# Filler matmuls on TensorE during the start-up of the first batch to hold its clock up

A Trainium2 kernel in raw Bass, reviewed for correctness before it was run.

## The reference

~~~python
import numpy as np
import jax
import jax.numpy as jnp
def _softmax(x, axis=-1):
    return jax.nn.softmax(x, axis=axis)
def _gelu(x):
    return jax.nn.gelu(x, approximate=True)
def _silu(x):
    return jax.nn.silu(x)
def _sigmoid(x):
    return jax.nn.sigmoid(x)
def _layernorm(x, axis=-1, eps=1e-05):
    m = jnp.mean(x, axis=axis, keepdims=True)
    v = jnp.var(x, axis=axis, keepdims=True)
    return (x - m) / jnp.sqrt(v + eps)
def _scatter_add(tgt, idx, src, axis=0):
    return tgt.at[idx].add(src)
def _segment_sum(src, seg, n):
    return jax.ops.segment_sum(src, seg, n)
kernel_name = 'mk_seq_postln_d1_jaxref_r4_67778f'
def setup_inputs(seed: int=0):
    np.random.seed(seed)
    _w = jnp.asarray
    def _L0_attn_setup():
        import math
        import jax, jax.numpy as jnp
        import numpy as np
        B, T, D, H = (4, 512, 256, 16)
        HD = D // H
        def apply_rope(x, base=10000.0):
            _, t, _, dh = x.shape
            half = dh // 2
            inv_freq = 1.0 / base ** (jnp.arange(half, dtype=jnp.float32) / float(half))
            pos = jnp.arange(t, dtype=jnp.float32)
            angles = pos[:, None] * inv_freq[None, :]
            sin = jnp.sin(angles)[None, :, None, :]
            cos = jnp.cos(angles)[None, :, None, :]
            x1 = x[..., :half]
            x2 = x[..., half:2 * half]
            rot1 = x1 * cos - x2 * sin
            rot2 = x1 * sin + x2 * cos
            return jnp.concatenate([rot1, rot2, x[..., 2 * half:]], axis=-1)
        key = jax.random.key(seed)
        k1, k2, k3 = jax.random.split(key, 3)
        x = jax.random.normal(k1, (B, T, D), dtype=jnp.float32)
        Wqkv = jax.random.normal(k2, (D, 3 * D), dtype=jnp.float32) / math.sqrt(D)
        Wo = jax.random.normal(k3, (D, D), dtype=jnp.float32) / math.sqrt(D)
        bo = jnp.zeros((D,), dtype=jnp.float32)
        return {'x': x, 'Wqkv': Wqkv, 'Wo': Wo, 'bo': bo}
    _L0_attn_in = _L0_attn_setup()
    def _L0_ffn_setup():
        import jax, jax.numpy as jnp
        import numpy as np
        B, N, D, H, E = (4, 256, 256, 16, 8)
        DK = D // H
        HID = 4 * D
        EPS = 1e-05
        def _layernorm(x, w, b):
            m = jnp.mean(x, axis=-1, keepdims=True)
            v = jnp.mean(jnp.square(x - m), axis=-1, keepdims=True)
            return (x - m) * jax.lax.rsqrt(v + EPS) * w + b
        def _msa(x, w_qkv, w_proj):
            b, n, d = x.shape
            qkv = (x @ w_qkv).reshape(b, n, 3, H, DK)
            q = qkv[:, :, 0].transpose(0, 2, 1, 3)
            k = qkv[:, :, 1].transpose(0, 2, 1, 3)
            v = qkv[:, :, 2].transpose(0, 2, 1, 3)
            attn = jnp.einsum('bhnd,bhmd->bhnm', q, k) * (1.0 / np.sqrt(DK))
            attn = jax.nn.softmax(attn, axis=-1)
            y = jnp.einsum('bhnm,bhmd->bhnd', attn, v)
            y = y.transpose(0, 2, 1, 3).reshape(b, n, d)
            return y @ w_proj
        def _moe_mlp(x, gate_w, gate_b, w1, w2):
            b, n, d = x.shape
            xf = x.reshape(b * n, d)
            logits = xf @ gate_w + gate_b
            one_hot = jax.nn.one_hot(jnp.argmax(logits, axis=-1), E, dtype=xf.dtype)
            h = jax.nn.gelu(jnp.einsum('td,edh->teh', xf, w1), approximate=True)
            y = jnp.einsum('teh,ehd->ted', h, w2)
            out = jnp.einsum('te,ted->td', one_hot, y)
            return out.reshape(b, n, d)
        key = jax.random.key(seed)
        ks = jax.random.split(key, 8)
        s = 0.02
        return {'x': jax.random.normal(ks[0], (B, N, D), jnp.float32), 'ln1_w': jnp.ones((D,), jnp.float32), 'ln1_b': jnp.zeros((D,), jnp.float32), 'w_qkv': jax.random.normal(ks[1], (D, 3 * D), jnp.float32) * s, 'w_proj': jax.random.normal(ks[2], (D, D), jnp.float32) * s, 'ln2_w': jnp.ones((D,), jnp.float32), 'ln2_b': jnp.zeros((D,), jnp.float32), 'gate_w': jax.random.normal(ks[3], (D, E), jnp.float32) * s, 'gate_b': jnp.zeros((E,), jnp.float32), 'w1': jax.random.normal(ks[4], (E, D, HID), jnp.float32) * s, 'w2': jax.random.normal(ks[5], (E, HID, D), jnp.float32) * s}
    _L0_ffn_in = _L0_ffn_setup()
    _d = {'L0_attn_x': _L0_attn_in['x'], 'L0_attn_Wqkv': _L0_attn_in['Wqkv'], 'L0_attn_Wo': _L0_attn_in['Wo'], 'L0_attn_bo': _L0_attn_in['bo'], 'L0_ffn_ln1_w': _L0_ffn_in['ln1_w'], 'L0_ffn_ln1_b': _L0_ffn_in['ln1_b'], 'L0_ffn_w_qkv': _L0_ffn_in['w_qkv'], 'L0_ffn_w_proj': _L0_ffn_in['w_proj'], 'L0_ffn_ln2_w': _L0_ffn_in['ln2_w'], 'L0_ffn_ln2_b': _L0_ffn_in['ln2_b'], 'L0_ffn_gate_w': _L0_ffn_in['gate_w'], 'L0_ffn_gate_b': _L0_ffn_in['gate_b'], 'L0_ffn_w1': _L0_ffn_in['w1'], 'L0_ffn_w2': _L0_ffn_in['w2']}
    _x0 = _d['L0_attn_x']
    _d['L0_attn_x'] = jax.random.normal(jax.random.fold_in(jax.random.key(seed), 1), (8, 512, 256), dtype=_x0.dtype)
    del _x0
    return _d
def reference(L0_attn_x, L0_attn_Wqkv, L0_attn_Wo, L0_attn_bo, L0_ffn_ln1_w, L0_ffn_ln1_b, L0_ffn_w_qkv, L0_ffn_w_proj, L0_ffn_ln2_w, L0_ffn_ln2_b, L0_ffn_gate_w, L0_ffn_gate_b, L0_ffn_w1, L0_ffn_w2):
    def _L0_attn_ref(x, Wqkv, Wo, bo):
        import math
        import jax, jax.numpy as jnp
        import numpy as np
        B, T, D, H = (4, 512, 256, 16)
        HD = D // H
        def apply_rope(x, base=10000.0):
            _, t, _, dh = x.shape
            half = dh // 2
            inv_freq = 1.0 / base ** (jnp.arange(half, dtype=jnp.float32) / float(half))
            pos = jnp.arange(t, dtype=jnp.float32)
            angles = pos[:, None] * inv_freq[None, :]
            sin = jnp.sin(angles)[None, :, None, :]
            cos = jnp.cos(angles)[None, :, None, :]
            x1 = x[..., :half]
            x2 = x[..., half:2 * half]
            rot1 = x1 * cos - x2 * sin
            rot2 = x1 * sin + x2 * cos
            return jnp.concatenate([rot1, rot2, x[..., 2 * half:]], axis=-1)
        b, t, d = x.shape
        qkv = x @ Wqkv
        q, k, v = jnp.split(qkv, 3, axis=-1)
        q = q.reshape(b, t, H, HD)
        k = k.reshape(b, t, H, HD)
        v = v.reshape(b, t, H, HD)
        q = apply_rope(q)
        k = apply_rope(k)
        q = q / jnp.sqrt(jnp.sum(q * q, axis=-1, keepdims=True) + 1e-06)
        k = k / jnp.sqrt(jnp.sum(k * k, axis=-1, keepdims=True) + 1e-06)
        attn = jnp.einsum('bthd,bshd->bhts', q, k) / math.sqrt(HD)
        attn = jax.nn.softmax(attn, axis=-1)
        out = jnp.einsum('bhts,bshd->bthd', attn, v).reshape(b, t, d)
        return out @ Wo + bo
    def _L0_ffn_ref(x, ln1_w, ln1_b, w_qkv, w_proj, ln2_w, ln2_b, gate_w, gate_b, w1, w2):
        import jax, jax.numpy as jnp
        import numpy as np
        B, N, D, H, E = (4, 256, 256, 16, 8)
        DK = D // H
        HID = 4 * D
        EPS = 1e-05
        def _layernorm(x, w, b):
            m = jnp.mean(x, axis=-1, keepdims=True)
            v = jnp.mean(jnp.square(x - m), axis=-1, keepdims=True)
            return (x - m) * jax.lax.rsqrt(v + EPS) * w + b
        def _msa(x, w_qkv, w_proj):
            b, n, d = x.shape
            qkv = (x @ w_qkv).reshape(b, n, 3, H, DK)
            q = qkv[:, :, 0].transpose(0, 2, 1, 3)
            k = qkv[:, :, 1].transpose(0, 2, 1, 3)
            v = qkv[:, :, 2].transpose(0, 2, 1, 3)
            attn = jnp.einsum('bhnd,bhmd->bhnm', q, k) * (1.0 / np.sqrt(DK))
            attn = jax.nn.softmax(attn, axis=-1)
            y = jnp.einsum('bhnm,bhmd->bhnd', attn, v)
            y = y.transpose(0, 2, 1, 3).reshape(b, n, d)
            return y @ w_proj
        def _moe_mlp(x, gate_w, gate_b, w1, w2):
            b, n, d = x.shape
            xf = x.reshape(b * n, d)
            logits = xf @ gate_w + gate_b
            one_hot = jax.nn.one_hot(jnp.argmax(logits, axis=-1), E, dtype=xf.dtype)
            h = jax.nn.gelu(jnp.einsum('td,edh->teh', xf, w1), approximate=True)
            y = jnp.einsum('teh,ehd->ted', h, w2)
            out = jnp.einsum('te,ted->td', one_hot, y)
            return out.reshape(b, n, d)
        x = x + _msa(_layernorm(x, ln1_w, ln1_b), w_qkv, w_proj)
        x = x + _moe_mlp(_layernorm(x, ln2_w, ln2_b), gate_w, gate_b, w1, w2)
        return x
    x = L0_attn_x
    x = _layernorm(x + _L0_attn_ref(x, L0_attn_Wqkv, L0_attn_Wo, L0_attn_bo), axis=-1)
    x = _layernorm(x + _L0_ffn_ref(x, L0_ffn_ln1_w, L0_ffn_ln1_b, L0_ffn_w_qkv, L0_ffn_w_proj, L0_ffn_ln2_w, L0_ffn_ln2_b, L0_ffn_gate_w, L0_ffn_gate_b, L0_ffn_w1, L0_ffn_w2), axis=-1)
    return x
_drawn_inputs = setup_inputs
def setup_inputs(seed=0):
    import zlib
    import numpy as np
    out = dict(_drawn_inputs(seed))
    spreads = {'L0_attn_bo': (0.0, 0.1),
     'L0_ffn_ln1_w': (1.0, 0.6),
     'L0_ffn_ln1_b': (0.0, 0.8),
     'L0_ffn_ln2_w': (1.0, 0.6),
     'L0_ffn_ln2_b': (0.0, 1.469),
     'L0_ffn_gate_b': (0.0, 0.403)}
    factors = {'L0_ffn_w_qkv': 4.889, 'L0_ffn_w_proj': 5.285}
    for name, (base, spread) in spreads.items():
        noise = np.random.default_rng([zlib.crc32(name.encode()), seed]).standard_normal(out[name].shape)
        drawn = base * np.exp(spread * noise) if base else spread * noise
        out[name] = jnp.asarray(drawn.astype(out[name].dtype))
    for name, factor in factors.items():
        out[name] = (out[name] * factor).astype(out[name].dtype)
    return out
~~~

## The kernel before

This version passed the check below.

Parts that the change does not touch are left out, as marked.

~~~python
from contextlib import ExitStack
import numpy as np
import concourse.bass as bass
from concourse import mybir
FP32 = mybir.dt.float32
BF16 = mybir.dt.bfloat16
I32 = mybir.dt.int32
U32 = mybir.dt.uint32
ALU = mybir.AluOpType
ACT = mybir.ActivationFunctionType
AX = mybir.AxisListType
BATCH, T, D, H = 8, 512, 256, 16
HD = D // H
P = 128
TT = T // P
KD = D // P
HALF = HD // 2
E = 8
HEADS_AT_ONCE = 4
GROUPS = H // HEADS_AT_ONCE
QUADS = GROUPS * TT
CHUNKS = QUADS * HEADS_AT_ONCE
VW = 32
VS = HD + 1
Q_SLOTS = (0, 1, 2, 0, 1, 0)
K_SLOTS = (0, 0, 0, 1, 1, 2)
STACK = HD * len(Q_SLOTS)
ROW_STEP = 2 * len(Q_SLOTS)
NEG = 3
STACK_DMAS = 2 * len(Q_SLOTS)
F = 4 * D
KF = F // P
TILES = BATCH * T // P + E - 1
LOG_P = P.bit_length() - 1
EPS = 1e-5
SCALE = 1.0 / HD ** 0.5
ROOM = BATCH * T
ROW = 2 * D + 1
ROUTE_STEPS = 10
SPLIT_STEPS = 7
MAX_LEAD = 6
ROWS_AHEAD = 6
EARLY = ROWS_AHEAD
LATE = TILES - EARLY
PROBS = 4
LAST_A = BATCH - 1
LAST = 2 * BATCH - 1
STAGES = 2 * BATCH + 2
PROJECTED = (
    dict(qA=(0, 3), qB=(1, 2), kA=(2, 3), kB=(3, 3), sq=(3, 3), aq=(4, 3), nq=(6, 0), sk=(6, 1),
         uq=(7, 1), ak=(7, 2), hq=(7, 2), lq=(8, 0), nk=(8, 2), uk=(9, 2), hk=(9, 3), lk=(10, 1),
         V0=(12, 0), V1=(14, 0)),
    dict(T0=(-2, 2), T1=(-1, 2), qA=(0, 0), qB=(1, 3), mq=(3, 0), kA=(3, 3), kB=(5, 3),
         mk=(7, 0), V0=(8, 3), V1=(10, 3), NG0=(14, 1)))
ATTENDED = (
    dict(TO0=(7, 3), TO1=(11, 3), TO2=(15, 3)),
    dict(NG1=(2, 2), NG2=(6, 0), TO0=(7, 3), NG3=(10, 1), TO1=(11, 0), TO2=(15, 3)))
FINISHED = (
    dict(TO3=(2, 3), TP0=(4, 0), TP1=(6, 3), WO0=(9, 3), WO1=(10, 2), R1=(11, 1), N10=(12, 0),
         N11=(12, 2), R2=(13, 1), N20=(14, 0), N21=(14, 2)),
    dict(TO3=(2, 0), TP0=(3, 2), WO0=(4, 3), TP1=(5, 1), M0=(5, 2), WO1=(7, 0), R2=(7, 1),
         N20=(8, 0), M1=(8, 0), HT0=(9, 3), N21=(10, 0), GT0=(11, 3), HT1=(13, 0), GT1=(13, 3),
         RT=(15, 0)))
PE_LAG = ({}, {})
ACT_LAG = (dict(other=1),
           dict(T1=0, qA=3, qB=3, kA=6, mq=6, kB=5, mk=3, V0=5, V1=6, NG1=0, TP0=2, R2=3,
            HT1=0, other=1))
DVE_LAG = (dict(other=0),
           dict(qA=3, qB=6, kA=6, kB=6, TO0=4, TO1=1, TO2=6, N20=2, N21=3, GT0=3, GT1=2,
            RT=1, M0=5, M1=1, other=0))
POOL_LAG = (dict(other=0), dict(mq=1, other=0))
SP_LAG = (dict(other=0), dict(mk=3, other=0))
COPY_AFTER = (1, 2)
PROJ_BANK = ("T0", "T1", "qA", "qB", "kA", "kB", "nq", "nk", "V0", "V1")
OUT_BANK = ("TO", "TP", "WO", "HT", "GT", "RT", "NG")
PARTS_OF = (("qA", "qB"), ("kA", "kB"))
def second(b):
    return b >= BATCH
def batches(n):
    there = lambda b: b if 0 <= b < 2 * BATCH else None
    return there(n), there(n - 1), there(n - 2)
def tasks(n, q, j, lag):
    now, found = CHUNKS * n + HEADS_AT_ONCE * q + j, []
    for stage in (n - 1, n, n + 1):
        projected, attended, finished = batches(stage)
        for b, places in ((finished, FINISHED), (attended, ATTENDED), (projected, PROJECTED)):
            if b is not None and (b, places) != (LAST, FINISHED):
                late = lag[second(b)]
                found += [(name, b) for name, (quad, chunk) in places[second(b)].items()
                          if CHUNKS * stage + HEADS_AT_ONCE * quad + chunk
                          + late.get(name, late.get("other", 0)) == now]
    return found
class Ring:
    def __init__(self, name, banks, sem):
        self.banks, self.uses = banks, {}
        self.used = [0] * len(banks)
        self.filled = sem(f"{name}_filled")
        self.drained = [sem(f"{name}_drained{i}") for i in range(len(banks))]
    def add(self, b, use, i):
        self.uses[b, use] = (len(self.uses) + 1, i, self.used[i])
        self.used[i] += 1
    def bank(self, b, use):
        return self.banks[self.uses[b, use][1]]
    def drain_sem(self, b, use):
        return self.drained[self.uses[b, use][1]]
    def free(self, b, use):
        _, i, before = self.uses[b, use]
        return self.drained[i], before
    def full(self, b, use):
        return self.filled, self.uses[b, use][0]
    def empty(self, b, use):
        _, i, before = self.uses[b, use]
        return self.drained[i], before + 1
def wait(eng, sem, value):
    if value > 0:
        eng.wait_ge(sem, value)
def program(nc, x, x_t, w_qkv1, w_o1, b_o, ln_t, w_qkv2, w_o2, gate_w, gate_b,
            w1, w2, cos_t, sin_t, head_sum, ident, route_consts, ones_pairs, out):
    ctx = ExitStack()
    with ctx:
        def sb(name, shape, dt=FP32):
            return ctx.enter_context(nc.sbuf_tensor(name, shape, dt))
        sems = {}
        def sem(name):
            if name not in sems:
                sems[name] = ctx.enter_context(nc.semaphore(name))
            return sems[name]
        def dram(name, shape, dt=FP32):
            return nc.dram_tensor(name, shape, dt).ap()
        x1_dram = dram("x1_dram", [BATCH, T, D])
        h1_dram = dram("h1_dram", [BATCH, T, D])
        rows_dram = dram("rows_dram", [E * ROOM + P, ROW])
        out_rows = out.rearrange("b t d -> (b t) d")
        psum = [ctx.enter_context(nc.psum_tensor(f"bank{i}", [P, T], FP32)) for i in range(8)]
        ident_sb = sb("ident_sb", [P, P])
        ident_bf = sb("ident_bf", [P, P], BF16)
        head_sum_sb = sb("head_sum_sb", [P, P])
        cos_sb = sb("cos_sb", [P, T])
        sin_sb = sb("sin_sb", [P, T])
        wqkv_sb = sb("wqkv_sb", [P, 2, KD, 3 * D])
        wo_sb = sb("wo_sb", [P, 2, KD, D])
        rows_sb = sb("rows_sb", [P, D])
        o_space = sb("o_space", [P, 2, D])
        ln_sb = sb("ln_sb", [P, 2, 2, KD])
        gate_w_sb = sb("gate_w_sb", [P, KD, E])
        gate_b_sb = sb("gate_b_sb", [P, E])
        eps_sb = sb("eps_sb", [P, 2])
        logits = sb("logits", [P, TT, E])
        def carve(space, pieces):
            at, got = 0, []
            for dims, shape, dt in pieces:
                n = int(np.prod(list(shape.values()))) * (1 if dt == FP32 else 2) // (
                    1 if dt == FP32 else 4)
                piece = space[:, at:at + n]
                if dt != FP32:
                    piece = piece.bitcast(dt)
                got.append(piece.rearrange(f"p ({dims}) -> p {dims}", **shape))
                at += n
            assert at <= space.shape[1], (at, space.shape)
            return got
        w1_space = sb("w1_space", [P, E * KD * F])
        w2_space = sb("w2_space", [P, E * KF * D])
        work_space = sb("work_space", [P, 8710])
        q_stack, k_stack = carve(w1_space, [("s h t", dict(s=2, h=H, t=T), BF16)] * 2)
        probs, oT, v_aug, onT = carve(w2_space, [
            ("s j t", dict(s=PROBS, j=HEADS_AT_ONCE, t=T), FP32),
            ("a t", dict(a=1, t=T), FP32),
            ("s n", dict(s=2, n=TT * H * VS + VW - VS), FP32),
            ("u t k c", dict(u=2, t=2, k=KD, c=P), FP32)])
        turned_late = [space[:, :].rearrange("p (t k c) -> p t k c", t=2, k=KD)
                       for space in (cos_sb, sin_sb)]
        oT = oT[:, 0, :]
        trig, rest = carve(w2_space[:, (E - 2) * KF * D:], [
# ... lines 174 to 296 left out
        N_FIRST, N_LATER, N_CONST_OPS = 5, 10, 3
        st_banks, mx_banks, pv_bank = psum[0:4], (psum[3], psum[7]), psum[6]
        p_ring = Ring("proj", [psum[i] for i in (4, 0, 1, 2, 3, 5, 6, 7)], sem)
        o_ring = Ring("out", [psum[5], psum[7]], sem)
        mx_ring = Ring("max", mx_banks, sem)
        for n in range(-1, STAGES):
            for q in range(QUADS):
                for j in range(HEADS_AT_ONCE):
                    for name, b in tasks(n, q, j, PE_LAG):
                        if name in PROJ_BANK:
                            p_ring.add(b, name, 0 if b else len(p_ring.uses))
                        elif name[:2] in OUT_BANK:
                            o_ring.add(b, name, len(o_ring.uses) % 2 if n <= LAST_A else 0)
# ... lines 310 to 358 left out
        def stack_copies(eng, b, qk):
            stack, slots = ((q_stack, Q_SLOTS), (k_stack, K_SLOTS))[qk]
            wait(eng, scores, CHUNKS * (b - 1))
            for part in range(3):
                if part == 0 and second(b):
                    eng.wait_ge(high_done, 4 * (b - BATCH) + (2 * qk + 2))
                elif part == 0:
                    eng.wait_ge(p_step, 2 * SPLIT_STEPS * b + (SPLIT_STEPS * qk + 4))
                elif part == 1:
                    eng.wait_ge(mid_done, 2 * b + (qk + 1))
                else:
                    eng.wait_ge(parts_ready, 2 * b + (qk + 1))
                for slot in range(len(slots)):
                    for half in range(2 if slots[slot] == part else 0):
                        eng.dma_start(stack[2 * slot + half:STACK:ROW_STEP, b % 2, :, :],
                                      parts[:, qk, part, half, :]).then_inc(stack_in[qk], 16)
        def load_weights(eng, which, experts, free):
            for f in free:
                eng.wait_ge(*f)
            for e in experts:
                dst, src = ((w1_sb, w1), (w2_sb, w2))[which]
                eng.dma_start(dst[:, e, :, :], src[e].rearrange("(k p) f -> p k f", p=P)
                              ).then_inc(weights_in[which], 16)
        block = ctx.enter_context(nc.Block())
        @block.tensor
        def _(pe):
            pe.wait_ge(w_in, 16 * KD)
            def score(b, c):
                q, j = c // HEADS_AT_ONCE, c % HEADS_AT_ONCE
                g, kt = q // TT, q % TT
                rows = STACK + (NEG if second(b) else 0)
                if c == 0:
                    for arrived in stack_in:
                        pe.wait_ge(arrived, 16 * STACK_DMAS * (b + 1))
                if second(b) and j == 0 and kt == 0:
                    pe.wait_ge(neg_in, 16 * GROUPS * (b - BATCH) + 16 * (g + 1))
                bank, read = st_bank(b, c)
                wait(pe, exps, read)
                nc.tensor.matmul(bank[:, :],
                                 k_stack[0:rows, b % 2, HEADS_AT_ONCE * g + j,
                                         kt * P:(kt + 1) * P],
                                 q_stack[0:rows, b % 2, HEADS_AT_ONCE * g + j, :],
                                 start=True, stop=True).then_inc(scores, 1)
            def pv(b, q):
                if q == 0:
                    pe.wait_ge(*p_ring.empty(b, "V0"))
                    pe.wait_ge(*p_ring.empty(b, "V1"))
                g, kt = q // TT, q % TT
                pe.wait_ge(exps, CHUNKS * b + HEADS_AT_ONCE * (q + 1))
                if kt == 0:
                    wait(pe, oT_ready, GROUPS * b + g)
                for j in range(HEADS_AT_ONCE):
                    at = (kt * H + HEADS_AT_ONCE * g + j) * VS
                    last = nc.tensor.matmul(pv_bank[VW * j:VW * (j + 1), :],
                                            v_aug[:, 1 - b % 2, at:at + VW], probs[:, q % PROBS, j, :],
                                            start=(kt == 0), stop=(kt == TT - 1))
                last.then_inc(pv_done, 1)
            def max_score(b, g, c):
                h, qt = HEADS_AT_ONCE * g + c // TT, c % TT
                if g == 0 and c == 0:
                    for arrived in stack_in:
                        pe.wait_ge(arrived, 16 * STACK_DMAS * (b + 1))
                    if b == BATCH:
                        pe.wait_ge(exps, CHUNKS * LAST_A)
                        pe.wait_ge(o_ring.drained[1], o_used_by_a)
                wait(pe, *mx_ring.free(b, (g, c)))
                nc.tensor.matmul(mx_ring.bank(b, (g, c))[:, :],
                                 q_stack[0:STACK, b % 2, h, qt * P:(qt + 1) * P],
                                 k_stack[0:STACK, b % 2, h, :], start=True, stop=True
                                 ).then_inc(mx_ring.filled, 1)
            def task(name, b):
                kind, u = name[:2], int(name[-1]) if name[-1].isdigit() else 0
                if name in PROJ_BANK:
                    ring = p_ring
                elif kind in OUT_BANK:
                    ring = o_ring
                else:
                    return
                bank = ring.bank(b, name)
                wait(pe, *ring.free(b, name))
                if name in ("T0", "T1"):
                    pe.wait_ge(x_in[b % 2], 16 * (b // 2) + 16)
                    for t in range(TT):
                        last = nc.tensor.transpose(bank[:, t * P:(t + 1) * P],
                                                   x_sb[:, t, u * P:(u + 1) * P], ident_sb[:, :])
                elif name in ("qA", "qB", "kA", "kB"):
                    if name == "qA" and second(b):
                        pe.wait_ge(*ring.empty(b, "T0"))
                        pe.wait_ge(*ring.empty(b, "T1"))
                    elif name == "qA":
                        pe.wait_ge(x_in[b % 2], 16 * (b // 2) + 16)
                    c = ("qA", "qB", "kA", "kB").index(name)
                    for k in range(KD):
                        last = nc.tensor.matmul(bank[:, :],
                                                wqkv_sb[:, second(b), k, c * P:(c + 1) * P],
                                                x_transposed(b)[:, k, :],
                                                start=(k == 0), stop=(k == KD - 1))
                elif name in ("nq", "nk"):
                    if b == 0 and name == "nq":
                        pe.wait_ge(consts_in, 16 * N_FIRST)
                    pe.wait_ge(sq_added, 2 * b + (1 if name == "nq" else 2))
                    last = nc.tensor.matmul(bank[:, :], head_sum_sb[:, :], sq[:, 0, :],
                                            start=True, stop=True)
                elif name in ("V0", "V1"):
                    for j in range(2):
                        tt = 2 * u + j
                        for k in range(KD):
                            last = nc.tensor.matmul(bank[:, j * D:(j + 1) * D],
                                                    x_transposed(b)[:, k, tt * P:(tt + 1) * P],
                                                    wqkv_sb[:, second(b), k, 2 * D:3 * D],
                                                    start=(k == 0), stop=(k == KD - 1))
                elif kind == "TO":
                    pe.wait_ge(oT_ready, GROUPS * b + u + 1)
                    for t in range(TT):
                        last = nc.tensor.transpose(bank[:, t * P:(t + 1) * P],
                                                   oT[:, t * P:(t + 1) * P], ident_sb[:, :])
                elif kind == "NG":
                    pe.wait_ge(neg_ready, GROUPS * (b - BATCH) + (u + 1))
                    rows = bank[0:NEG * HEADS_AT_ONCE, 0:T // 2].bitcast(BF16)
                    for qt in range(TT):
                        last = nc.tensor.transpose(
                            rows[:, qt * P:(qt + 1) * P],
                            neg_parts[:, qt, :, :].rearrange("p a h -> p (a h)"), ident_bf[:, :])
                elif kind == "TP":
                    pe.wait_ge(*ring.empty(b, f"TO{GROUPS - 1}"))
                    for t in range(2):
                        for k in range(KD):
                            at = (2 * t + k) * P
                            last = nc.tensor.transpose(bank[:, at:at + P],
                                                       on[:, 2 * u + t, k * P:(k + 1) * P],
                                                       ident_sb[:, :])
                elif kind == "WO":
                    pe.wait_ge(*ring.empty(b, f"TP{u}"))
                    for t in range(2):
                        for k in range(KD):
                            last = nc.tensor.matmul(bank[:, t * D:(t + 1) * D], turned_of(b, u)[:, t, k, :],
                                                    wo_sb[:, second(b), k, :],
                                                    start=(k == 0), stop=(k == KD - 1))
                elif kind == "HT":
                    pe.wait_ge(hn_ready, TT * b + 2 * u + 2)
                    for t in range(2):
                        for k in range(KD):
                            at = (2 * t + k) * P
                            last = nc.tensor.transpose(bank[:, at:at + P],
                                                       hn[:, 2 * u + t, k * P:(k + 1) * P],
                                                       ident_sb[:, :])
                elif kind == "GT":
                    pe.wait_ge(*ring.empty(b, f"HT{u}"))
                    for t in range(2):
                        for k in range(KD):
                            last = nc.tensor.matmul(bank[:, t * E:(t + 1) * E], turned_of(b, u)[:, t, k, :],
                                                    gate_w_sb[:, k, :],
                                                    start=(k == 0), stop=(k == KD - 1))
                elif name == "RT":
                    pe.wait_ge(one_hot_ready, b - BATCH + 1)
                    for back in range(TT + 1):
                        last = nc.tensor.matmul(
                            bank[:, back * E:(TT + 1) * E],
                            ones_bf[:, :] if back else earlier_bf[:, :],
                            one_hot[:, 0:TT + 1 - back, :].rearrange("p t e -> p (t e)"),
                            start=(back == 0), stop=(back == TT))
                last.then_inc(ring.filled, 1)
            for n in range(-1, STAGES):
                projected, attended, finished = batches(n)
                if n == 1:
                    pe.wait_ge(later_in, 16 * N_LATER)
                    pe.wait_ge(consts_set, N_CONST_OPS)
                    pe.wait_ge(ident_ready, 1)
                    pe.wait_ge(pool_set, 1)
                for q in range(QUADS):
                    largest = max_tiles(n, q)
                    for j in range(HEADS_AT_ONCE):
                        if attended is not None:
                            score(attended, HEADS_AT_ONCE * q + j)
                        for tile in largest[j:j + 1]:
                            max_score(*tile)
                        if j == 1:
                            for b, quad in pv_quad(n, q):
                                pv(b, quad)
                        for name, b in tasks(n, q, j, PE_LAG):
                            task(name, b)
            for c in range(2):
                pe.wait_ge(*mx_ring.empty(LAST, (GROUPS - 1, HEADS_AT_ONCE * TT - 1 - c)))
            pe.wait_ge(early_ready, 1)
            def transpose_in(j):
                pe.wait_ge(rows_arrived[j % ROWS_AHEAD], 16 * (j // ROWS_AHEAD) + 16)
                wait(pe, xsT_ready, KD * j)
                for k in range(KD):
                    last = nc.tensor.transpose(psum[4][:, k * P:(k + 1) * P],
                                               rows_in[:, j % ROWS_AHEAD, k * P:(k + 1) * P],
                                               ident_sb[:, :])
                last.then_inc(xs_T, 1)
            def up(j, halves=(0, 1)):
                pe.wait_ge(xsT_ready, KD * j + KD)
                pe.wait_ge(w1_ready, j + 1)
                for n in halves:
                    wait(pe, gelu_done, 2 * j + (n - 3))
                    for f in range(KF // 2):
                        at = (n * KF // 2 + f) * P
                        for k in range(KD):
                            last = nc.tensor.matmul(
                                psum[2 * (j % 2) + n][:, f * P:(f + 1) * P],
                                w1_tile[j % 2][:, k, at:at + P], xsT[:, j % 2, k, :],
                                start=(k == 0), stop=(k == KD - 1))
                    last.then_inc(up_done, 1)
            def expert_of(j):
                return pe.value_load(tile_expert[0:1, j:j + 1], min_val=0, max_val=E - 1)
            def down(j, e):
                pe.wait_ge(gelu_done, 2 * j + 2)
                wait(pe, sum_done, j - 1)
                for k in range(KF):
                    last = nc.tensor.matmul(
                        psum[5 + j % 2][:, 0:D], hidT[:, j % 2, k, :],
                        w2_sb[:, bass.ds(e, 1), k, :].rearrange("p a d -> p (a d)"),
                        start=(k == 0), stop=(k == KF - 1))
                last.then_inc(down_done, 1)
            transpose_in(0)
            task("TO3", LAST)
            up(0, (0,))
            task("TP0", LAST)
            task("TP1", LAST)
            transpose_in(1)
            up(0, (1,))
            task("WO0", LAST)
            task("WO1", LAST)
            up(1)
            task("HT0", LAST)
            task("HT1", LAST)
            transpose_in(2)
            task("GT0", LAST)
            task("GT1", LAST)
            up(2, (0,))
            task("RT", LAST)
            up(2, (1,))
            pe.wait_ge(weights_in[1], 16 * E)
            down(0, expert_of(0))
            transpose_in(3)
            down(1, expert_of(1))
            for j in range(3, TILES):
                if j - 1 == EARLY:
                    pe.wait_ge(tiles_ready, 1)
                e = expert_of(j - 1)
                up(j)
                if j + 1 < TILES:
                    transpose_in(j + 1)
                down(j - 1, e)
            down(TILES - 1, expert_of(TILES - 1))
        @block.scalar
        def _(act):
            def exp(b, c):
                q, j = c // HEADS_AT_ONCE, c % HEADS_AT_ONCE
                act.wait_ge(scores, CHUNKS * b + (c + 1))
                if j == 0:
                    wait(act, pv_done, QUADS * b + q + 1 - PROBS)
                nc.scalar.activation(probs[:, q % PROBS, j, :], st_bank(b, c)[0][:, :],
                                     ACT.Exp, scale=SCALE).then_inc(exps, 1)
            def group_out(b, g):
                act.wait_ge(pv_done, QUADS * b + TT * (g + 1))
                if g:
                    act.wait_ge(*o_ring.full(b, f"TO{g - 1}"))
                elif b:
                    act.wait_ge(*o_ring.full(b - 1, f"TO{GROUPS - 1}"))
                nc.scalar.activation(oT[:, :], pv_bank[:, :], ACT.Copy).then_inc(oT_ready, 1)
            def task(name, b):
                kind, u = name[:2], int(name[-1]) if name[-1].isdigit() and name not in ("R1", "R2") else 0
                p, o = p_ring, o_ring
                if name in ("T0", "T1") and second(b):
                    act.wait_ge(*p.full(b, name))
                    nc.scalar.activation(xT[:, u, :], p.bank(b, name)[:, :], ACT.Identity,
                                         scale=ln_sb[:, 0, 0, u:u + 1], bias=ln_sb[:, 0, 1, u:u + 1]
                                         ).then_inc(p.drain_sem(b, name), 1)
                elif name in ("qA", "qB", "kA", "kB") and second(b):
                    qk, half = "qk".index(name[0]), "AB".index(name[1])
                    act.wait_ge(*p.full(b, name))
# ... lines 633 to 644 left out
                elif name in ("nq", "nk"):
# ... lines 646 to 648 left out
                    nc.scalar.activation(rs[:, :], p.bank(b, name)[:, :], ACT.Ln,
                                         bias=eps_sb[:, 1:2]).then_inc(p.drain_sem(b, name), 1)
                    act.wait_ge(*p.empty(b, name))
                    nc.scalar.activation(rs[:, :], rs[:, :], ACT.Exp, scale=-0.5
                                         ).then_inc(rs_ready, 1)
                elif name == "lk" and b == 0:
                    stack_copies(act, b, 1)
                elif name in ("mq", "mk"):
                    qk = "qk".index(name[1])
                    for half in PARTS_OF[qk]:
                        act.wait_ge(*p.empty(b, half))
                    nc.scalar.activation(parts[:, qk, 1, :, :], rest[:, qk, :, :], ACT.Copy
                                         ).then_inc(mid_done, 1)
# ... lines 662 to 669 left out
                elif kind == "NG":
                    act.wait_ge(*o.full(b, name))
                    wait(act, neg_in, 16 * GROUPS * (b - BATCH) + 16 * u)
                    nc.scalar.activation(neg_T[:, :],
                                         o.bank(b, name)[0:NEG * HEADS_AT_ONCE, 0:T // 2]
                                         .bitcast(BF16), ACT.Copy
                                         ).then_inc(o.drain_sem(b, name), 1)
                    act.wait_ge(*o.empty(b, name))
                    act.dma_start(q_stack[STACK:STACK + NEG, b % 2,
                                          HEADS_AT_ONCE * u:HEADS_AT_ONCE * (u + 1), :],
                                  neg_T[:, :]).then_inc(neg_in, 16)
                elif kind in ("TP", "HT"):
# ... lines 682 to 686 left out
                    if kind == "TP":
                        if b == BATCH:
                            act.wait_ge(*p.empty(LAST_A, "kB"))
                        nc.scalar.activation(turned_of(b, u).rearrange("p t k c -> p (t k c)"),
                                             o.bank(b, name)[:, :], ACT.Copy
# ... lines 692 to 717 left out
            def load_x(b):
                if b > BATCH:
                    act.wait_ge(*p_ring.full(b - 1, "T1"))
                elif b > 1:
                    act.wait_ge(*p_ring.full(b - 2, "V1"))
                if second(b):
                    for stored in h_out:
# ... lines 725 to 729 left out
            def load_residual(b):
                if b:
                    act.wait_ge(*o_ring.empty(b - 1, "WO1"))
                if second(b):
                    for stored in x_out:
# ... lines 735 to 738 left out
            load_x(0)
            act.dma_start(cos_sb[:, :], cos_t).then_inc(trig_in, 16)
            act.dma_start(sin_sb[:, :], sin_t).then_inc(trig_in, 16)
            nc.scalar.preload_act_table_set("natural_log_exp_and_others")
# ... lines 743 to 792 left out
        def _(dve):
# ... lines 794 to 806 left out
            def max_tile(b, g, c):
                dve.wait_ge(*mx_ring.full(b, (g, c)))
                ve.tensor_reduce(negm[:, c % TT, c // TT:c // TT + 1],
                                 mx_ring.bank(b, (g, c))[:, :],
                                 axis=AX.X, op=ALU.max, negate=True
                                 ).then_inc(mx_ring.drain_sem(b, (g, c)), 1)
            def neg_split(b, g):
                last_tile = HEADS_AT_ONCE * TT - 1
                dve.wait_ge(*mx_ring.empty(b, (g, last_tile - 1)))
                dve.wait_ge(*mx_ring.empty(b, (g, last_tile)))
                if g:
                    dve.wait_ge(*o_ring.full(b, f"NG{g - 1}"))
# ... lines 819 to 871 left out
            def rows_of_tokens(b, own):
                ring = o_ring
                sums = ring.bank(b, "RT")
                dve.wait_ge(*ring.full(b, "RT"))
                wait(dve, rows_free, own)
                ve.tensor_copy(row_sb[:, :, 2 * D].bitcast(U32), token[:, :]
# ... lines 878 to 881 left out
                ve.tensor_tensor(next_row[:, 0:E], next_row[:, 0:E], sums[:, TT * E:(TT + 1) * E],
                                 ALU.add).then_inc(ring.drain_sem(b, "RT"), 1)
                ve.tensor_scalar(token[:, :], token[:, :], float(T), None, ALU.add
                                 ).then_inc(route_step, 1)
# ... lines 886 to 889 left out
                routing_step(own, 10, ve.tensor_copy(slot_u[:, :], slot_f[:, :]))
                dve.wait_ge(*ring.empty(b, "RT"))
                ve.memset(wait_cell[:, :], 0.0).then_inc(slots_ready, 1)
            def moments(which, u):
# ... lines 894 to 902 left out
            def task(name, b):
                kind, u = name[:2], int(name[-1]) if name[-1].isdigit() else 0
                p, o = p_ring, o_ring
                if name in ("aq", "ak"):
                    dve.wait_ge(sq_done, 2 * b + ("qk".index(name[1]) + 1))
                    ve.tensor_tensor(sq[:, 0, :], sq[:, 0, :], sq[:, 1, :], ALU.add
                                     ).then_inc(sq_added, 1)
                elif name in ("qA", "qB", "kA", "kB"):
                    qk, half = "qk".index(name[0]), "AB".index(name[1])
                    bank = p.bank(b, name)
                    if not second(b):
# ... lines 914 to 916 left out
                        turned = trig_of(b, qk)
                        first, then = (sin_sb, cos_sb) if half else (cos_sb, sin_sb)
                        ve.tensor_tensor(turned[:, 2 * half, :], bank[:, :], first[:, :], ALU.mult)
                        ve.tensor_tensor(turned[:, 2 * half + 1, :], bank[:, :], then[:, :],
# ... lines 921 to 937 left out
                elif kind == "TO":
# ... lines 939 to 941 left out
                    if u or b:
                        dve.wait_ge(*(o.empty(b, f"TO{u - 1}") if u else
                                      o.empty(b - 1, f"TO{GROUPS - 1}")))
                    stepping(ve.reciprocal(own, heads[:, :, :, HD]))
                    if u == 0 and b:
# ... lines 947 to 953 left out
                elif kind == "WO":
# ... lines 955 to 966 left out
                    if not second(b):
                        dve.wait_ge(*o.empty(b, name))
                        moments(0, u)
                elif kind in ("M0", "M1"):
                    dve.wait_ge(*o.empty(b, f"WO{u}"))
                    moments(1, u)
                elif kind == "N1":
# ... lines 974 to 988 left out
                elif kind == "GT":
# ... lines 990 to 994 left out
                    if u:
                        dve.wait_ge(*o.empty(b, "GT0"))
                        dve.wait_ge(*o.empty(b, "GT1"))
                        one_hots(b - BATCH)
                elif name == "RT":
# ... lines 1000 to 1041 left out
            def late_experts():
                step = lambda k, op: table_step(18 + k, op)
                dve.wait_ge(*o_ring.empty(LAST, "RT"))
                dve.wait_ge(sum_ready, 2 * BATCH)
                step(1, ve.tensor_tensor(counts[:, :], next_row[one, 0:E], room_c[one, 0:E],
# ... lines 1047 to 1171 left out
        def _(pool):
# ... lines 1173 to 1177 left out
            def task(name, b):
                kind, u = name[:2], int(name[-1]) if name[-1].isdigit() else 0
                if name in ("qB", "kB") and not second(b):
                    qk = "qk".index(name[0])
                    for half in PARTS_OF[qk]:
                        pool.wait_ge(*p_ring.empty(b, half))
                    wait(pool, parts_ready, 2 * b + (qk - 1))
                    turned = trig_of(b, qk)
# ... lines 1186 to 1200 left out
                elif kind == "WO" and second(b):
                    pool.wait_ge(*o_ring.empty(b, name))
                    pool.tensor_tensor(row_sb[:, 2 * u:2 * u + 2, D:2 * D],
                                       res_sb[:, 2 * u:2 * u + 2, :], xo[:, 2 * u:2 * u + 2, :],
# ... lines 1205 to 1241 left out
        def _(sp):
# ... lines 1243 to 1245 left out
            first = (
                (head_sum_sb[:, :], head_sum), (ident_sb[:, :], ident),
                (wqkv_sb[:, 0, 0, 2 * D:3 * D], w_qkv1[0:P, 2 * D:3 * D]),
                (wqkv_sb[:, 0, 1, 2 * D:3 * D], w_qkv1[P:D, 2 * D:3 * D]),
# ... lines 1250 to 1312 left out
def lay_out(**inputs):
# ... lines 1314 to 1321 left out
    return {
# ... lines 1323 to 1330 left out
        "route_consts": np.concatenate([
            np.triu(np.ones((P, P)), 1), np.tile(E - np.arange(E), (P, 1)),
            np.tile(ROOM * np.arange(E + 1), (P, 1)), np.tile(np.arange(TILES), (P, 1)),
# ... lines 1334 to 1337 left out
def kernel(**inputs):
# ... lines 1339 to 1342 left out
    for name, a in lay_out(**inputs).items():
        a = np.ascontiguousarray(a)
        arrays[f"in_{name}_dram"] = a
        args[name] = nc.dram_tensor(f"in_{name}_dram", a.shape, mybir.dt.from_np(a.dtype),
                                    kind="ExternalInput").ap()
    args["out"] = nc.dram_tensor("out_0_dram", (BATCH, T, D), FP32, kind="ExternalOutput").ap()
# ... lines 1349 to 1351 left out
~~~

## The change

TensorE sits idle at the start of the kernel, while the first inputs arrive and while VectorE prepares the squared sums for `nq`, so its clock gate can fall back to the slow state. The change adds `keep_clock(n)`, which issues `n` full-width matmuls of `head_sum_sb` against `cos_sb` into the PSUM bank of batch 0's `qA` and discards the result. Twelve are issued when stage 0 begins, ahead of the first projection, and three before `nq` of batch 0, once `qA` has been drained. No semaphore is incremented, so the ring counts stay as they were.

~~~diff
--- before.py
+++ after.py
@@ -69,8 +69,9 @@
            dict(qA=3, qB=6, kA=6, kB=6, TO0=4, TO1=1, TO2=6, N20=2, N21=3, GT0=3, GT1=2,
             RT=1, M0=5, M1=1, other=0))
 POOL_LAG = (dict(other=0), dict(mq=1, other=0))
 SP_LAG = (dict(other=0), dict(mk=3, other=0))
+WARM = (3, 12)
 COPY_AFTER = (1, 2)
 PROJ_BANK = ("T0", "T1", "qA", "qB", "kA", "kB", "nq", "nk", "V0", "V1")
 OUT_BANK = ("TO", "TP", "WO", "HT", "GT", "RT", "NG")
 PARTS_OF = (("qA", "qB"), ("kA", "kB"))
@@ -455,8 +456,10 @@
                                                 start=(k == 0), stop=(k == KD - 1))
                 elif name in ("nq", "nk"):
                     if b == 0 and name == "nq":
                         pe.wait_ge(consts_in, 16 * N_FIRST)
+                        pe.wait_ge(*ring.empty(0, "qA"))
+                        keep_clock(WARM[0])
                     pe.wait_ge(sq_added, 2 * b + (1 if name == "nq" else 2))
                     last = nc.tensor.matmul(bank[:, :], head_sum_sb[:, :], sq[:, 0, :],
                                             start=True, stop=True)
                 elif name in ("V0", "V1"):
@@ -517,10 +520,16 @@
                             ones_bf[:, :] if back else earlier_bf[:, :],
                             one_hot[:, 0:TT + 1 - back, :].rearrange("p t e -> p (t e)"),
                             start=(back == 0), stop=(back == TT))
                 last.then_inc(ring.filled, 1)
+            def keep_clock(n):
+                for _ in range(n):
+                    nc.tensor.matmul(p_ring.bank(0, "qA")[:, :], head_sum_sb[:, :], cos_sb[:, :],
+                                     start=True, stop=True)
             for n in range(-1, STAGES):
                 projected, attended, finished = batches(n)
+                if n == 0:
+                    keep_clock(WARM[1])
                 if n == 1:
                     pe.wait_ge(later_in, 16 * N_LATER)
                     pe.wait_ge(consts_set, N_CONST_OPS)
                     pe.wait_ge(ident_ready, 1)
~~~

## The check

The check is the build for the chip, then a run in the instruction-level simulator with its race detector on. The run must end, and the outputs must be finite and agree with the reference within bounds. The ways it can end:

A. it passes
B. a data race: two accesses to the same memory (SBUF, PSUM or DRAM) that nothing orders, a PSUM bank conflict among them
C. a semaphore race: a wait that different increments can meet, or an increment or clear that is not ordered with a wait and can change what the wait sees
D. deadlock or hang: instructions wait on each other for ever, whether the build finds the cycle, the simulator stops, or the run times out
E. NaN or inf turns up in an output or on the way
F. wrong values: finite, but they differ from the reference by more than the check allows
G. a read of memory that was never written or still holds another tile's data, or an access out of bounds
H. the build refuses the kernel: no space, an operand or instruction that the hardware rules do not allow, or a check of the builder such as low-precision accumulation
I. the chip stops the program with an error

## The review, before the run

**Where the calls land.** Stage -1 has no task, because batch 0's earliest place is `qA=(0, 3)` in stage 0 and `PE_LAG` is empty. So `keep_clock(WARM[1])` at `n == 0` is the first TensorE work in the program. The only wait before it is `pe.wait_ge(w_in, 16 * KD)`.

**Operands of the twelve matmuls (least trusted).**
- `head_sum_sb` is written by a DMA in SP's `first` list. The TensorE wait that covers it is `pe.wait_ge(consts_in, 16 * N_FIRST)`, inside `nq` at quad 6. That is later in TensorE's order than the twelve reads.
- `cos_sb` is written by `act.dma_start(cos_sb[:, :], cos_t).then_inc(trig_in, 16)`, issued after `load_x(0)`. TensorE never waits on `trig_in`. It could learn of that load through VectorE's drain of `qA`, but that comes after these matmuls.
- `w_in` expects 32, two DMAs, by its name and count the two row halves of the weights. It says nothing about either tensor. The Trainium skill's DMA page says that DMAs, even on one queue, are ordered only by waiting for the completion semaphore.

The DMA writes of `[P, P]` and `[P, T]` and the matmul reads of the same bytes are therefore unordered. That the product is thrown away does not help, since the reads are still accesses. The timing is also tight: cos follows the batch 0 load of x on ACT, and TensorE starts as soon as the weights land. The matmul may well read bytes that are not yet written, which the simulator holds as NaN. Whatever the twelve matmuls leave in bank 4 would be overwritten by `qA` with `start=True`, so it would not reach the output, but a check on the way could refuse the unwritten read.

**Operands of the three matmuls before `nq`.** `consts_in` at 80 covers `head_sum_sb`. `ring.empty(0, "qA")` means VectorE has finished multiplying bank 4 by cos and sin. VectorE must have waited for `trig_in` to do that in the version that passed, so the order on `cos_sb` is inherited. Safe.

**PSUM bank 4.** Batch 0's eight projection uses take banks 4, 0, 1, 2, 3, 5, 6, 7 in order, so `qA` has `psum[4]`.
- The first call writes it before any reader exists; `qA` follows on the same engine with `start=True`.
- The second call writes after the drain count reaches 1. The next user is batch 1's `qA`, again TensorE, in order and starting afresh.
- Scores use banks 0 to 3, `pv_bank` is 6, and the out ring is 5 and 7. No bank conflict found.

**Semaphore counts.** `keep_clock` increments nothing, so `ring.filled` and the `drained` values keep their meaning. No semaphore race found.

**Deadlock.** The new wait on `qA`'s drain needs only `qA` itself, issued much earlier. `sq_added` for `nq` already implies the rotation of `qA`, so no cycle is added.

**Later reuse of `cos_sb`.** `turned_late` overwrites it from `b == BATCH`, behind `p.empty(LAST_A, "kB")`. That follows both calls in TensorE order. Safe.

**Shapes and build.** A `[128, 128]` stationary operand and a `[128, 512]` fp32 moving operand fill one 2 KiB bank exactly. `keep_clock` is defined after `task` but before the first call. Nothing here for the build to refuse.

**Numerics.** No consumer reads the filler product, so the final values do not change.

The open suspicion is the stage 0 call, which has neither `consts_in` nor `trig_in` in front of it. The race detector should report a DMA write against a TensorE read. A NaN or unwritten-read report is the alternative if that check fires before the DMA write is recorded.

A 0.05, B 0.66, C 0.01, D 0.01, E 0.13, F 0.01, G 0.11, H 0.01, I 0.01

Forecast: B.

## The result

The version failed with a data race.

~~~text
RaceCondition: Single-core race (core 0)
READ(cos_sb) without proper synchronization with prior op WRITE(cos_sb) that updates trig_in to 16, but this READ only waited on trig_in >= 0. The prior op is SDMA packets on HWDGE queue of Activation (qActDynamicHW) engines 0,1,2,3,4,5,6,7,8,9,10,11,12,13,14,15 (#1 on engine 0).
Prior Instruction I-9869 : ACT DMACopy out=[dt.float32@cos_sb_set:[[512, 128], [1, 512]]] in=[dt.float32@in_cos_t_dram_set:[[512, 128], [1, 512]]] queue=qActDynamicHW mode=Copy oob_is_err=True cce_op=AluOpType.bypass single_packet=False ant_dge_precooked=True  update:S[trig_in]+=16
Current Instruction I-53 :  PE Matmult wait:S[w_in]>=32 out=[dt.float32@bank4_set:[[512, 128], [1, 512]]] in=[dt.float32@cos_sb_set:[[512, 128], [1, 512]], dt.float32@head_sum_sb_set:[[128, 128], [1, 128]]] start_tensor_calc=True stop_tensor_calc=True tile_size=(128, 128) tile_position=(0, 0) 
~~~

## The repair

A later version passed the same check. Against the failing version:

~~~diff
--- before.py
+++ after.py
@@ -452,18 +452,19 @@
                     for k in range(KD):
                         last = nc.tensor.matmul(bank[:, :],
                                                 wqkv_sb[:, second(b), k, c * P:(c + 1) * P],
                                                 x_transposed(b)[:, k, :],
                                                 start=(k == 0), stop=(k == KD - 1))
                 elif name in ("nq", "nk"):
                     if b == 0 and name == "nq":
                         pe.wait_ge(consts_in, 16 * N_FIRST)
                         pe.wait_ge(*ring.empty(0, "qA"))
+                        pe.wait_ge(trig_in, 32)
                         keep_clock(WARM[0])
                     pe.wait_ge(sq_added, 2 * b + (1 if name == "nq" else 2))
                     last = nc.tensor.matmul(bank[:, :], head_sum_sb[:, :], sq[:, 0, :],
                                             start=True, stop=True)
                 elif name in ("V0", "V1"):
                     for j in range(2):
                         tt = 2 * u + j
                         for k in range(KD):
                             last = nc.tensor.matmul(bank[:, j * D:(j + 1) * D],
@@ -521,21 +522,20 @@
                             one_hot[:, 0:TT + 1 - back, :].rearrange("p t e -> p (t e)"),
                             start=(back == 0), stop=(back == TT))
                 last.then_inc(ring.filled, 1)
             def keep_clock(n):
                 for _ in range(n):
                     nc.tensor.matmul(p_ring.bank(0, "qA")[:, :], head_sum_sb[:, :], cos_sb[:, :],
                                      start=True, stop=True)
             for n in range(-1, STAGES):
                 projected, attended, finished = batches(n)
-                if n == 0:
+                if n == 1:
                     keep_clock(WARM[1])
-                if n == 1:
                     pe.wait_ge(later_in, 16 * N_LATER)
                     pe.wait_ge(consts_set, N_CONST_OPS)
                     pe.wait_ge(ident_ready, 1)
                     pe.wait_ge(pool_set, 1)
                 for q in range(QUADS):
                     largest = max_tiles(n, q)
                     for j in range(HEADS_AT_ONCE):
                         if attended is not None:
                             score(attended, HEADS_AT_ONCE * q + j)
~~~

## Which parts matter

Each of these was run through the same check:

- only the part of the repair at lines 461 to 461 (from `keep_clock(WARM[0])`) of the failing version: failed with a data race, as before
- only the part of the repair at lines 530 to 532 (from `if n == 0:`) of the failing version: passed the check

## Why

**The fault.** The change adds `if n == 0:` / `keep_clock(WARM[1])` at the top of the stage loop. Each of its twelve matmuls reads `head_sum_sb[:, :]` and `cos_sb[:, :]`.

The loop starts at `n = -1`, but no TensorE task falls there. Batch 0 starts with `qA=(0, 3)` and `PE_LAG` is empty. So the twelve matmuls are the first TensorE work, and the only wait before them is `pe.wait_ge(w_in, 16 * KD)`, which is 32.

`cos_sb` is filled by `act.dma_start(cos_sb[:, :], cos_t).then_inc(trig_in, 16)`. Nothing TensorE has waited on by then depends on that DMA having completed.

**The message.** The current instruction, I-53, is a PE Matmult into `bank4` that reads `cos_sb` and `head_sum_sb` and carries `wait:S[w_in]>=32`. That is the wait at the head of the TensorE program, so I-53 is the first of the twelve. The prior instruction is the ACT DMA into `cos_sb`, which takes `trig_in` to 16. "this READ only waited on trig_in >= 0" means that no wait, direct or through another engine, stands between them.

**What removes it.** The repair at lines 530 to 532 moves `keep_clock(WARM[1])` from `n == 0` to `n == 1`, and this part alone passed the check. By then TensorE has gone through all of stage 0, including `nq` of batch 0 with these waits:
- `pe.wait_ge(consts_in, 16 * N_FIRST)`, which is 80;
- `pe.wait_ge(*ring.empty(0, "qA"))`, which says that VectorE has finished multiplying bank 4 by `cos_sb` and `sin_sb`.

VectorE's own wait for those loads is in lines left out. Since the three matmuls in `nq` and the twelve at `n == 1` read `cos_sb` without a `trig_in` wait on TensorE and passed, the drain of `qA` carries the order.

Bank 4 is free at the new place. Batch 0's `qA` has been drained, and every projection use from batch 1 on is a TensorE write that comes later in order.

**What does not matter.** `pe.wait_ge(trig_in, 32)` before `keep_clock(WARM[0])` failed as before when added alone. It stands at quad 6 of stage 0, after the twelve matmuls in TensorE's order, and a later wait cannot order earlier reads. With the move in place it repeats an order that already exists.

**Cure or silence.** The move is a real cure, because the reads now come after the write has completed. It also drops the filler before the first projection: the twelve matmuls now run at the start of stage 1. To keep them at stage 0, waits on `trig_in` for 32 and on `consts_in` for 80 could be put before the call there (not run). Such waits could delay the first projection.

**Not settled.** `head_sum_sb` was loaded by SP with no covering wait before the twelve reads, so the same race on it is to be expected, but the tool stopped at `cos_sb`. No timing is shown, so whether the filler helps in either place is unknown.

## On a chip

The code gives no sign of harm to the outputs: the product is never read, and `qA` of batch 0 writes bank 4 next with `start=True`, which by the Trainium skill's page "PSUM — Partial Sum Buffer" overwrites what stood there. The matmuls could read old or half-loaded bytes, but only into a discarded result. No chip run is shown.

## The review in hindsight

The review was right. The deciding step was to place the first call in TensorE's order, "So `keep_clock(WARM[1])` at `n == 0` is the first TensorE work in the program", and then to ask of each operand which semaphore TensorE had waited on. It did not let the discarded result excuse the unordered reads.

It also treated the two calls apart. It judged the three matmuls before `nq` safe on `cos_sb` through the drain of `qA`. The run of the moved call alone bears this out, since those three still had no `trig_in` wait and passed.

Two smaller points went beyond what the result confirms. The race on `head_sum_sb` was not reported, only the one on `cos_sb`. The alternative of an unwritten or NaN read did not come first: the message lists the DMA write as the prior operation.

## What to carry to other kernels

Filler work whose result is thrown away still reads its operands, and the race detector judges those reads like any other. When instructions are added near the start of an engine's program, list each operand's load and find, earlier in the same engine's order, a wait for the full count of that load's semaphore, or for the completion of another engine's instruction that itself came after such a wait. A later DMA on the same ACT or SP queue does not serve when it uses fewer SDMA engines than the load, since its completion says nothing about the load's other engines. A wait added further down the program does nothing for reads above it, as the run of the `trig_in` line alone shows.
